# A change to a kernel

A Trainium2 kernel in raw Bass. Each change is traced through the code before it is run; then its result is given, and at the end why.

## The inputs

From the reference program:

~~~python
kernel_name = 'mk_flamingo_gated_d2_seqx_r2_3e72f8'
~~~

The reference program's inputs, by name, type and shape:

~~~text
x: float32 [2, 2048, 512]
ctx_1024: float32 [2, 154, 512]
mask_BxSxS2_ik0: int32 [2, 2048, 154]
g_xattn: float32 [2]
g_ffn: float32 [2]
L0_xattn_wq_w: float32 [512, 512]
L0_xattn_wk_w: float32 [512, 512]
L0_xattn_wv_w: float32 [512, 512]
L0_xattn_dense_w: float32 [512, 512]
L0_xattn_wq_b: float32 [512]
L0_xattn_wk_b: float32 [512]
L0_xattn_wv_b: float32 [512]
L0_xattn_dense_b: float32 [512]
L0_ffn_W1: float32 [512, 2048]
L0_ffn_b1: float32 [2048]
L0_ffn_W2: float32 [2048, 512]
L0_ffn_b2: float32 [512]
L1_xattn_Wq: float32 [512, 512]
L1_xattn_bq: float32 [512]
L1_xattn_Wk: float32 [512, 512]
L1_xattn_bk: float32 [512]
L1_xattn_Wv: float32 [512, 512]
L1_xattn_bv: float32 [512]
L1_xattn_qn_scale: float32 [512]
L1_xattn_qn_bias: float32 [512]
L1_xattn_kn_scale: float32 [512]
L1_xattn_kn_bias: float32 [512]
L1_xattn_vn_scale: float32 [512]
L1_xattn_vn_bias: float32 [512]
L1_xattn_Wo: float32 [512, 512]
L1_xattn_bo: float32 [512]
L1_ffn_w1: float32 [512, 2048]
L1_ffn_b1: float32 [2048]
L1_ffn_w2: float32 [2048, 512]
L1_ffn_b2: float32 [512]
~~~

## The kernel

This version passes the check below. Parts that the changes do not touch are left out, as marked.

~~~python
import concourse.bass as bass
from concourse import mybir
from concourse.alu_op_type import AluOpType as ALU
from contextlib import ExitStack
from dataclasses import dataclass
import math
import numpy as np
DT = mybir.dt
F32, F32R, BF16, F16, I32 = DT.float32, DT.float32r, DT.bfloat16, DT.float16, DT.int32
ACT = mybir.ActivationFunctionType
AX = mybir.AxisListType
B, S, D = 2, 2048, 512
KEYS, HEADS, DH = 154, 16, 32
INNER = 2048
P = 128
KT = D // P
MT = INNER // P
GH = P // DH
CHUNK = 512
QT = CHUNK // P
CPB = S // CHUNK
NCH = B * CPB
TAIL = KEYS - P
SLOT = 32
KPAD = P + SLOT
# ... lines 26 to 33 left out
T2, T8 = 2048, 8192
EARLY = 8 * T2
# ... lines 36 to 38 left out
KEYS_AT = 29 * T2
MIDDLE = 42 * T2
LATE = 67 * T2
LAST = 95 * T2
ODD = 103 * T2
def hi_lo_matmul(nc, out, lhs, rhs, first, last):
    passes = ((0, 0), (0, 1), (1, 0))
    for n, (a, b) in enumerate(passes):
        done = nc.tensor.matmul(out, lhs[a], rhs[b], start=first and n == 0,
                                stop=last and n == len(passes) - 1)
    return done
@dataclass
class Keys:
# ... lines 52 to 59 stand in the diff
    def __init__(self, nc, ctx, prefix):
        self.nc, self.ctx, self.prefix, self.sems = nc, ctx, prefix, []
# ... lines 62 to 75 left out
    def at(self, name, offset, shape, dt=F32):
        with ExitStack() as skip:
            if offset:
                skip.enter_context(self.nc.sbuf_tensor(f"{self.prefix}_{name}_skip", [P, offset // 4], F32))
            return skip.enter_context(self.nc.sbuf_tensor(f"{self.prefix}_{name}", shape, dt))
# ... lines 81 to 88 left out
def constants_phase(nc, ident, ident_bf, gates, ident_dram, gates_dram):
    with ExitStack() as ctx:
# ... lines 91 to 98 left out
        def _(act):
            act.wait_ge(loaded, 32)
            nc.scalar.activation(gates[:, :], gates[:, :], ACT.Tanh).then_inc(cast, 1)
            nc.scalar.activation(ident_bf[:, :], ident[:, :], ACT.Copy).then_inc(cast, 1)
class Front:
# ... lines 104 to 108 left out
        self.hi, self.lo, self.raw = ({x: place.at(f"{x}_{y}", o + T8 * i, [P, KT * D], dt)
                                       for x, o in base.items()}
                                      for i, y, dt in ((0, "hi", F32R), (1, "lo", F32R), (1, "raw", F32)))
# ... lines 112 to 121 left out
    def after(self, name, half=-1):
# ... lines 123 to 128 left out
    def round_hi(self, act, name):
        x = name.rstrip("01")
        act.wait_ge(self.loaded[name], 16)
        for a, b in self.parts[name]:
            self.nc.scalar.activation(self.hi[x][:, a:b], self.raw[x][:, a:b], ACT.Copy).then_inc(self.s_hi, 1)
    def take_lo(self, dve, name):
        x = name.rstrip("01")
        for i, (a, b) in enumerate(self.parts[name]):
            dve.wait_ge(self.s_hi, self.after(name, i))
            self.nc.vector.tensor_tensor(self.lo[x][:, a:b], self.raw[x][:, a:b],
                                         self.hi[x][:, a:b].bitcast(F32), ALU.subtract).then_inc(self.s_lo, 1)
def layer_phase(nc, pre, w, ident, ident_bf, gate, gate_f, norm, place, x_in, front, ahead, src,
                mid, dst):
    with ExitStack() as ctx:
        n = Named(nc, ctx, pre + "lay")
        at = place.at
# ... lines 145 to 152 stand in the diff
        ctx_v = [x[:, :].rearrange("p (b k c) -> p b k c", b=B, k=KT) for x in ctx_v]
        k_nat = at("k_nat", MIDDLE + 21 * T2, [P, 2 * B, D])
        v_nat = at("v_nat", LATE + 6 * T8, [P, B, D])
        kv_rows = at("kv_rows", LATE + 6 * T8 + 2 * T2, [P, 2, D])
        v_rows = at("v_rows", LATE + 3 * T8, [P, 2, D])
        k_all = at("k_all", LATE + 4 * T8, [P, B, KT, KPAD])
        pick_raw = at("pick_raw", MIDDLE + T2, [P, 2 * KT, P])
        qT0 = None if norm else [at(f"qT0_{x}", EARLY + i * T8, [P, KT, CHUNK], F32R)
                                 for i, x in enumerate(("hi", "lo"))]
        if norm:
# ... lines 163 to 173 stand in the diff
        qT1 = [at(f"qT1_{x}", MIDDLE + 5 * T2 + i * T8, [P, KT, CHUNK], F32R)
               for i, x in enumerate(("hi", "lo"))]
        p_main = at("p_main", MIDDLE + 13 * T2, [P, 2, GH, CHUNK])
        p_tail = at("p_tail", MIDDLE + 21 * T2, [P, KT, CHUNK])
        xT = [at(f"xT_{x}", LATE + i * T8, [P, KT, CHUNK], F32R) for i, x in enumerate(("hi", "lo"))]
        cT = xT
        c_sb = at("c_sb", LATE + 2 * T8, [P, 2, KT, CHUNK])
        s_sb = at("s_sb", LATE + 4 * T8, [P, CHUNK])
# ... lines 182 to 210 left out
        hold, gather = small("hold", [P, 1]), small("gather", [P, HEADS])
        q_col = small("q_col", [P, 2, KT])
# ... lines 213 to 220 left out
        bank = [n.ps(f"bank{i}", [P, 512]) for i in range(2)]
        score = n.ps("score", [P, GH + 2, 512])
        values, sums = score[:, GH, :], score[:, GH + 1, :]
# ... lines 224 to 226 left out
        kv_zeroed, kv_ps, kv_bias = n.sem("kv_zeroed"), n.sem("kv_ps"), n.sem("kv_bias")
        kv_st, kv_agg, kv_eps, kv_rs = (n.sem(s) for s in ("kv_st", "kv_agg", "kv_eps", "kv_rs"))
        k_col_done, k_norm, kT_ps, k_out = (n.sem(s) for s in ("k_col_done", "k_norm", "kT_ps", "k_out"))
        k_hi, bd_done, k_lo = n.sem("k_hi"), n.sem("bd_done"), n.sem("k_lo")
        v_scaled, v_ready, v_placed = n.sem("v_scaled"), n.sem("v_ready"), n.sem("v_placed")
# ... lines 232 to 238 left out
        q_ps, q_hi, q_lo = n.sem("q_ps"), n.sem("q_hi"), n.sem("q_lo")
        q_row, q_st, q_agg, q_eps, q_rs, q_norm = (n.sem(s) for s in
                                                   ("q_row", "q_st", "q_agg", "q_eps", "q_rs", "q_norm"))
        qT_ps, q_filled = n.sem("qT_ps"), n.sem("q_filled")
# ... lines 243 to 248 left out
        score_ps, exp_done = n.sem("score_ps"), n.sem("exp_done")
# ... lines 250 to 270 left out
        qT_of = lambda it: qT1 if norm or it % 2 else qT0
# ... lines 272 to 276 left out
        SEED0 = 4
        N_SEED = NM - SEED0
# ... lines 279 to 284 stand in the diff
                           (keys.v_main if u % 2 == 0 else v_nat)[:, (u - 4) // 2, :])
        kT_bank = lambda b, t: score[:, 2 + t // 2, :] if b == 0 else (values if t < 2 else sums)[:, :]
        @block.sync
        def _(sp):
# ... lines 289 to 308 left out
                    sp.dma_start(maskT_in[:, i, :], w["maskT"][it, i]).then_inc(maskT_in_sem[i], 16)
            def load_residual(i):
# ... lines 311 to 317 stand in the diff
                sp.dma_start(x_in[:, :, :], src_v[last]).then_inc(last_loaded, 16)
            def store(i):
# ... lines 320 to 326 left out
            def weights(m):
                if m < 2:
                    sp.wait_ge(q_ps, KT * NCH)
# ... lines 330 to 353 left out
            sp.dma_start(pick_raw[:, :, :], w["pick"]).then_inc(consts_in, 16)
            sp.dma_start(e_main[:, :, :], w["e_main"]).then_inc(consts_in, 16)
            sp.dma_start(e_tail[:, :], w["e_tail"]).then_inc(consts_in, 16)
            sp.dma_start(gather[:, :], w["gather"]).then_inc(consts_in, 16)
            sp.dma_start(gate_bias[:, :], w["bd_rows"]).then_inc(consts_in, 16)
            sp.dma_start(q_col[:, :, :], w["q_col"]).then_inc(consts_in, 16)
# ... lines 360 to 367 left out
            sp.wait_ge(kv_ps, 8)
# ... lines 369 to 415 left out
        def _(pool):
# ... lines 417 to 419 left out
            nc.gpsimd.memset(keys.v_tail[:, :, :, :], 0.0).then_inc(kv_zeroed, 1)
            nc.gpsimd.memset(keys.bd[:, :, :, :, :].bitcast(F32), 0.0).then_inc(kv_zeroed, 1)
# ... lines 422 to 434 left out
            def rstd_of(it, mv_done, eps_done, done, m, r, e):
                pool.wait_ge(mv_done, QT * it + QT)
                nc.gpsimd.tensor_tensor(r[:, :], m[:, :, 1], e, ALU.add).then_inc(eps_done, 1)
# ... lines 438 to 444 left out
            def add_bias(i, rows):
# ... lines 446 to 449 left out
                to = x_in if i == last else xg
                nc.gpsimd.tensor_tensor(to[:, :, :], to[:, :, :],
                                        rows[:, :].unsqueeze(1).broadcast_to([P, QT, D]),
                                        ALU.add).then_inc(xg_done, 1)
            def widen(it, ts):
                pool.wait_ge(recip_done, it + 1)
                for t in ts:
                    if KT * it + t >= RB:
                        pool.wait_ge(rT_ps, KT * it + t - RB + 1)
                    nc.gpsimd.tensor_copy(
                        r_wide[:, t % RB, :, :].rearrange("p q (j d) -> p (q j) d", j=GH),
                        rs[:, t, :, :].rearrange("p q j -> p (q j)").unsqueeze(2)
                        .broadcast_to([P, QT * GH, DH])).then_inc(widened, 1)
# ... lines 463 to 468 left out
            def kv_rstd_of(u):
                pool.wait_ge(kv_agg, u + 1)
                nc.gpsimd.tensor_scalar(kv_rstd[:, u:u + 1], kv_mv[:, u, 1:2], HEAD_LN_EPS, None,
                                        ALU.add).then_inc(kv_eps, 1)
# ... lines 473 to 476 left out
                x_rstd_of(0)
# ... lines 478 to 486 stand in the diff
            x_rstd_of(1)
# ... lines 488 to 523 left out
        def _(act):
# ... lines 525 to 530 left out
            def k_out_of(b):
                if norm:
                    act.wait_ge(k_col_done, 1)
                for t in range(KT):
                    act.wait_ge(kT_ps, b * KT + t // 2 * 2 + 2)
                    src = kT_bank(b, t)[:, (t % 2) * 256:(t % 2) * 256 + KPAD]
                    if norm:
                        nc.scalar.activation(k_all[:, b, t, :], src, ACT.Identity,
                                             scale=k_col[:, 0, t:t + 1],
                                             bias=k_col[:, 1, t:t + 1]).then_inc(k_out, 1)
                    else:
                        nc.scalar.activation(k_all[:, b, t, :], src, ACT.Copy,
                                             scale=float(DH) ** -0.5).then_inc(k_out, 1)
            def k_hi_of(b):
# ... lines 545 to 566 stand in the diff
                for k in ks:
                    act.wait_ge(xT_ps, KT * i + k + 1)
# ... lines 569 to 591 stand in the diff
                    act.wait_ge(c_out, KT * it)
# ... lines 593 to 595 left out
                nc.scalar.activation(max_banks(it, m).rearrange("p a (h k) -> p a h k", h=2),
                                     mask_add[:, m % QT, :].unsqueeze(1).unsqueeze(1)
                                     .broadcast_to([P, 2, 2, KEYS]), ACT.Copy).then_inc(seeded, 1)
# ... lines 599 to 607 left out
            def exps_tail(it):
                for t in range(KT):
                    act.wait_ge(score_ps, NS * it + t + 1)
                    if it:
                        act.wait_ge(p_used, KT * (it - 1) + t + 1)
                    nc.scalar.activation(p_tail[:, t, :], score[:, t, :], ACT.Exp).then_inc(exp_done, 1)
            def exps_main(it, t):
                if KT * it + t >= 2:
                    act.wait_ge(p_used, KT * it + t - 1)
                for j in range(GH):
                    act.wait_ge(score_ps, NS * it + KT + GH * t + j + 1)
                    nc.scalar.activation(p_main[:, t % 2, j, :], score[:, j, :], ACT.Exp)\
                        .then_inc(exp_done, 1)
            def c_evict(it, t):
# ... lines 622 to 624 left out
                nc.scalar.activation(c_sb[:, it % 2, t, :], values[:, :], ACT.Copy).then_inc(c_out, 1)
            def s_evict(it):
                act.wait_ge(p_used, KT * it + KT)
# ... lines 628 to 634 stand in the diff
                    act.wait_ge(q_ps, KT * (it + 2) + KT)
                for t in ts:
                    act.wait_ge(c_normed, KT * it + t + 1)
                    nc.scalar.activation(cT[0][:, t, :], c_sb[:, it % 2, t, :], ACT.Copy)\
                        .then_inc(cT_hi, 1)
            def weights_hi(m):
                for i, ready in enumerate((w1_in, w2_in)):
# ... lines 642 to 644 left out
            def relu_hi(u):
# ... lines 646 to 648 left out
                nc.scalar.activation(full[u % 2][:, :], hid[u % 2][:, :], ACT.Relu,
                                     bias=b1[:, u % MT:u % MT + 1]).then_inc(h_full, 1)
# ... lines 651 to 655 left out
            def gelu_ends(u):
# ... lines 657 to 659 left out
                nc.scalar.activation(grid[u % 2][:, :], full[u % 2][:, :], ACT.Identity,
                                     bias=grid_bias[:, 2:3]).then_inc(gridded, 1)
# ... lines 662 to 666 left out
                nc.scalar.activation(at_grid[u % AB][:, :], grid[u % 2][:, :], ACT.Gelu,
                                     bias=grid_bias[:, 0:1]).then_inc(ends, 1)
                nc.scalar.activation(at_next[u % 2][:, :], grid[u % 2][:, :], ACT.Gelu,
                                     bias=grid_bias[:, 1:2]).then_inc(ends, 1)
            def rounded_hi(u):
                act.wait_ge(added, u + 1)
                nc.scalar.activation(at_grid[u % AB][:, :], at_grid[u % AB][:, :], ACT.Identity,
                                     bias=grid_bias[:, 3:4]).then_inc(rounded, 1)
# ... lines 675 to 677 left out
                nc.scalar.activation(h[0][u % HB][:, :], at_grid[u % AB][:, :], ACT.Identity,
                                     bias=grid_bias[:, 4:5]).then_inc(h_hi, 1)
# ... lines 680 to 691 left out
            if not norm:
                q_front(0, (2,))
            k_bd_of(0, (2, 3))
            if not norm:
                q_front(0, (3,))
# ... lines 697 to 703 stand in the diff
            for it in range(NCH):
# ... lines 705 to 741 left out
                elif not it:
# ... lines 743 to 763 stand in the diff
            if norm:
# ... lines 765 to 803 left out
            if norm:
                rounded_hi(MT * NCH - 1)
                for q in range(QT):
                    act.wait_ge(y_bias, QT * last + q + 1)
                    nc.scalar.activation(y_at[:, q, :], y_at[:, q, :], ACT.Identity,
                                         bias=grid_bias[:, 3:4]).then_inc(y_up, 1)
                    act.wait_ge(y_up, q + 1)
                    nc.scalar.activation(y_at[:, q, :], y_at[:, q, :], ACT.Identity,
                                         bias=grid_bias[:, 4:5]).then_inc(y_round, 1)
        @block.vector
        def _(dve):
# ... lines 815 to 834 left out
            def maskT_front(it):
                for i, to in enumerate((mask_tail[:, :], mask_main[:, it % 2, :])):
                    dve.wait_ge(maskT_in_sem[i], 16 * it + 16)
                    if it and not i:
                        dve.wait_ge(score_ps, NS * (it - 1) + KT)
# ... lines 840 to 844 left out
            def seed_main(it, t):
                dve.wait_ge(maskT_done, 2 * it + 2)
                for j in range(GH - 1):
                    dve.wait_ge(exp_done, NS * it + GH * t + j + 1)
                    nc.vector.tensor_copy(score[:, j, :], mask_main[:, it % 2, :]).then_inc(dve_seeded, 1)
            def xT_front(i, ks=range(KT)):
                to, ps = (xT if i < NCH else xTf), (bank if i <= NCH else tr)
                for k in ks:
                    dve.wait_ge(xT_hi, KT * i + k + 1)
# ... lines 854 to 867 stand in the diff
                    nc.vector.tensor_tensor(qn[:, q, :], bank[q % 2][:, :], q_rows[:, :], ALU.add)\
                        .then_inc(q_row, 1)
                    dve.wait_ge(q_row, QT * it + q + 1)
# ... lines 871 to 876 left out
            def q_norm_apply(it):
                dve.wait_ge(q_rs, it + 1)
                for q in range(QT):
# ... lines 880 to 891 stand in the diff
                heads = max_banks(it if norm else 0, m).rearrange("p a (h k) -> p a h k", h=2)
                to = maxes[:, q, :].rearrange("p (j c) -> p j c", c=DH)[:, :, t]
                nc.vector.tensor_reduce(to, heads, AX.X, ALU.max).then_inc(max_done, 1)
            def c_back(it, ts):
                for t in ts:
# ... lines 897 to 899 left out
                    nc.vector.tensor_tensor(c, c, bank[t % 2][:, :], ALU.mult).then_inc(c_normed, 1)
# ... lines 901 to 903 left out
            def c_mult(it, ts):
                for t in ts:
                    c = c_sb[:, it % 2, t, :]
                    dve.wait_ge(rT_ps, KT * it + t + 1)
                    nc.vector.tensor_tensor(c, c, bank[t % 2][:, :], ALU.mult).then_inc(c_normed, 1)
# ... lines 909 to 911 left out
            def lo_of(it, t):
                dve.wait_ge(cT_hi, KT * it + t + 1)
                nc.vector.tensor_tensor(cT[1][:, t, :], c_sb[:, it % 2, t, :],
                                        cT[0][:, t, :].bitcast(F32), ALU.subtract).then_inc(cT_lo, 1)
# ... lines 916 to 920 left out
            def y_back(it, q):
# ... lines 922 to 924 left out
                to = (x_in if it == last else xg)[:, q, :]
                nc.vector.scalar_tensor_tensor(to, bank[q % 2][:, :], gate, to, ALU.mult, ALU.add).then_inc(y_done, 1)
# ... lines 927 to 944 left out
            def gelu_parts(u):
# ... lines 946 to 951 left out
                nc.vector.tensor_tensor(at_next[s][:, :], at_next[s][:, :], at_grid[u % AB][:, :],
                                        ALU.subtract).then_inc(slope, 1)
# ... lines 954 to 967 left out
            def rounded_lo(u):
                dve.wait_ge(h_hi, u + 1)
                nc.vector.scalar_tensor_tensor(h[1][u % HB][:, :], at_grid[u % AB][:, :], -ROUND_256,
                                               h[0][u % HB][:, :].bitcast(F32), ALU.add,
                                               ALU.subtract).then_inc(h_lo, 1)
            def y_plain(f):
# ... lines 974 to 976 left out
                for q in range(QT):
                    if f == last:
                        dve.wait_ge(h_row, q + 1)
                    nc.vector.scalar_tensor_tensor(xg[:, q, :], score[:, q, :], gate_f, xg[:, q, :],
                                                   ALU.mult, ALU.add).then_inc(yf_done, 1)
# ... lines 982 to 989 left out
            def y_rounded(f, q):
                dve.wait_ge(y_bias, QT * f + q + 1)
                nc.vector.tensor_scalar(y_at[:, q, :], y_at[:, q, :], ROUND_256, ROUND_256, ALU.add,
                                        ALU.subtract).then_inc(y_round, 1)
# ... lines 994 to 996 left out
                nc.vector.scalar_tensor_tensor(xg[:, q, :], y_at[:, q, :], gate_f, xg[:, q, :],
                                               ALU.mult, ALU.add).then_inc(yf_done, 1)
            def kv_evict(u):
# ... lines 1000 to 1003 left out
                dve.wait_ge(kv_ps, u + 1)
# ... lines 1005 to 1011 left out
            def k_normalise(u):
                dve.wait_ge(kv_rs, u + 1)
                nc.vector.tensor_scalar(k_nat[:, u, :], k_nat[:, u, :], kv_mv[:, u, 0:1],
                                        kv_rstd[:, u:u + 1], ALU.subtract, ALU.mult).then_inc(k_norm, 1)
            def v_normalise(i):
# ... lines 1017 to 1019 left out
                nc.vector.scalar_tensor_tensor(kv_to(u), kv_to(u), kv_mv[:, u, 0:1], v_rows[:, 0, :],
                                               ALU.subtract, ALU.mult).then_inc(v_scaled, 1)
                dve.wait_ge(v_scaled, i + 1)
# ... lines 1023 to 1034 stand in the diff
            if given:
                xT_front(0)
# ... lines 1037 to 1054 left out
            if norm:
# ... lines 1056 to 1062 left out
                q_norm_stats(0)
                norm_apply(1)
# ... lines 1065 to 1078 stand in the diff
                if not norm:
                    if m in (4, 8, 12, 15):
# ... lines 1081 to 1090 left out
            for it in range(last):
# ... lines 1092 to 1098 left out
                if norm:
# ... lines 1100 to 1108 left out
                    q_rows_front(it + 1, (2, 3))
                    q_norm_stats(it + 1)
# ... lines 1111 to 1119 stand in the diff
                    c_low(it - 1, (0, 1))
                elif it:
# ... lines 1122 to 1124 left out
                if it and norm:
                    c_low(it - 1, (2, 3))
# ... lines 1127 to 1137 stand in the diff
                    y_back(it - 1, 3)
                else:
# ... lines 1140 to 1220 left out
            if norm:
# ... lines 1222 to 1226 left out
                for q in range(QT + 1):
                    if q < QT:
                        dve.wait_ge(h_row, q + 1)
                        nc.vector.tensor_tensor(y_at[:, q, :], score[:, q, :], out_bias[:, :], ALU.add)\
                            .then_inc(y_bias, 1)
                    if q:
                        dve.wait_ge(y_round, QT * last + q)
                        nc.vector.scalar_tensor_tensor(xg[:, q - 1, :], y_at[:, q - 1, :], gate_f,
                                                       xg[:, q - 1, :], ALU.mult, ALU.add)\
                            .then_inc(yf_done, 1)
            else:
# ... lines 1238 to 1244 stand in the diff
                to = bank if i <= NCH else tr
                for k in ks:
# ... lines 1247 to 1257 left out
                    elif i:
                        pe.wait_ge(q_free, KT * (i - 1) + 3 + k)
# ... lines 1260 to 1265 left out
            def kv_part(u, k):
# ... lines 1267 to 1273 left out
                elif u > 5 and k == 0:
                    pe.wait_ge(q_free, u - 3)
# ... lines 1276 to 1278 left out
                if k == KT - 1:
                    done.then_inc(kv_ps, 1)
            def kT_front(b):
# ... lines 1282 to 1284 left out
                for t in range(KT):
                    to, at = kT_bank(b, t), (t % 2) * 256
                    nc.tensor.transpose(to[:, at:at + P], k_nat[:, 2 * b, t * P:(t + 1) * P], ident[:, :])
                    nc.tensor.transpose(to[:, at + P:at + KPAD],
                                        k_nat[0:SLOT, 2 * b + 1, t * P:(t + 1) * P],
                                        ident[0:SLOT, 0:SLOT]).then_inc(kT_ps, 1)
            def q_front(it, ts):
                if it == 0:
                    pe.wait_ge(s_lo, front.after("wq"))
# ... lines 1294 to 1300 stand in the diff
                        if norm:
                            lhs = [x[:, k, t * P:(t + 1) * P] for x in xT]
                            rhs = [x[:, k * D:(k + 1) * D] for x in wq]
                        else:
                            lhs = [x[:, k * D + t * P:k * D + (t + 1) * P] for x in wq]
                            rhs = [x[:, k, :] for x in xT]
                        done = hi_lo_matmul(nc, bank[t % 2][:, :], lhs, rhs, k == 0, k == KT - 1)
                    done.then_inc(q_ps, 1)
            def qT_front(it, ts):
                pe.wait_ge(q_norm, QT * it + QT)
                for t in ts:
                    if t >= 2:
                        pe.wait_ge(q_filled, KT * it + t - 1)
                    elif it >= 2:
                        pe.wait_ge(c_normed, KT * (it - 2) + t + 3)
                    for q in range(QT):
                        done = nc.tensor.transpose(bank[t % 2][:, q * P:(q + 1) * P],
                                                   qn[:, q, t * P:(t + 1) * P], ident[:, :])
                    done.then_inc(qT_ps, 1)
            def max_of(it, m):
# ... lines 1321 to 1324 left out
                if q == 0:
                    pe.wait_ge(q_hi, KT * it + t + 1)
                if seed:
                    pe.wait_ge(seeded, N_SEED * (it - 1) + m - SEED0 + 1)
                elif m >= 2:
                    pe.wait_ge(max_done, NM * it + m - 1)
                elif it:
                    pe.wait_ge(exp_done, NS * it)
# ... lines 1333 to 1339 stand in the diff
                        nc.tensor.matmul(to, ident_bf[:, :], mask_add[:, q, :].unsqueeze(1)
                                         .broadcast_to([P, 2, KEYS]), start=True, stop=False)
                    done = nc.tensor.matmul(to, qT_of(it)[0][:, t, q * P:(q + 1) * P],
                                            keys.bd[:, b, t, 2 * a:2 * a + 2, :],
                                            start=not norm, stop=True, skip_group_check=seed)
                done.then_inc(max_ps, 1)
            def neg_front(it):
# ... lines 1347 to 1351 left out
                for q in range(QT):
                    done = nc.tensor.transpose(sums[:, q * P:(q + 1) * P], maxes[:, q, :], ident[:, :])
# ... lines 1354 to 1384 stand in the diff
                        if i == 0:
                            if not norm:
# ... lines 1387 to 1391 left out
                        nc.tensor.matmul(score[:, j, :], k2[a][rows[j], b, t, 0:P], q2[c][rows[j], t, :],
                                         start=i == 0 and not norm, stop=False, skip_group_check=norm)
                for j in range(GH):
                    nc.tensor.matmul(score[:, j, :], pick[rows[j], t, :], negT[rows[j], :],
                                     start=False, stop=True, skip_group_check=norm).then_inc(score_ps, 1)
            def values_of(it, t):
                b = it // CPB
                pe.wait_ge(exp_done, NS * it + KT + GH * (t + 1))
                if KT * it + t:
                    pe.wait_ge(c_out, KT * it + t)
# ... lines 1402 to 1408 stand in the diff
                                     start=True, stop=False, skip_group_check=True)
                for j in range(GH):
                    head = GH * t + j
                    done = nc.tensor.matmul(values[DH * j:DH * (j + 1), :],
                                            keys.v_main[:, b, DH * head:DH * (head + 1)],
                                            p_main[:, t % 2, j, :], start=False, stop=True,
                                            skip_group_check=True)
# ... lines 1416 to 1422 left out
                if t == 0:
                    for g in range(KT):
                        done = nc.tensor.matmul(sums[DH * g:DH * (g + 1), :], e_tail[:, :],
                                                p_tail[:, g, :], start=False, stop=False,
                                                skip_group_check=True)
                done.then_inc(p_used, 1)
            def sums_front(it):
# ... lines 1430 to 1432 left out
                for q in range(QT):
                    done = nc.tensor.matmul(sums[:, q * HEADS:(q + 1) * HEADS],
                                            s_sb[:, q * P:(q + 1) * P], gather[:, :],
                                            start=True, stop=True)
                done.then_inc(sT_ps, 1)
            def recips(it, ts):
                for t in ts:
                    pe.wait_ge(widened, KT * it + t + 1)
                    if t < 2 and it == last - 1:
                        pe.wait_ge(h_full, t + 1)
# ... lines 1443 to 1449 stand in the diff
                        pe.wait_ge(c_normed, KT * it + t - 1)
                    for q in range(QT):
                        done = nc.tensor.transpose(bank[t % 2][:, q * P:(q + 1) * P],
# ... lines 1453 to 1455 left out
            def y_back(it, i):
# ... lines 1457 to 1463 left out
                elif k == 0 and norm and it + 2 < NCH:
                    pe.wait_ge(q_filled, KT * (it + 2) + q + 3)
# ... lines 1466 to 1605 left out
def flamingo_kernel(nc, d, out):
    with ExitStack() as ctx:
        sb = lambda name, shape, dt=F32: ctx.enter_context(nc.sbuf_tensor(name, shape, dt))
        ident, ident_bf = sb("ident", [P, P]), sb("ident_bf", [P, P], BF16)
        gates = sb("gates", [P, 4])
        streams = [nc.dram_tensor(f"stream{i}", [B * S, D], F32).ap() for i in range(3)]
# ... lines 1612 to 1620 left out
        for layer in range(2):
            pre = f"l{layer}_"
            to = streams[2] if layer == 0 else out
# ... lines 1624 to 1627 left out
def kernel(**inputs):
# ... lines 1629 to 1647 left out
    for j in range(GH):
        maskT[:, 0, SLOT * j:SLOT * j + TAIL] = mt[:, P:]
    d["maskT"] = maskT
    pick = np.zeros((P, 2 * KT, P), f32)
    e_main = np.zeros((P, KT, DH), f32)
    e_tail = np.zeros((P, DH), f32)
    gather = np.zeros((P, HEADS), f32)
# ... lines 1655 to 1666 stand in the diff
    for layer, names in enumerate((("wq_w", "wk_w", "wv_w", "dense_w", "wq_b", "wk_b", "wv_b", "dense_b"),
# ... lines 1668 to 1693 left out
~~~

## The check

Each version is built for the chip and then run in the instruction-level simulator with its race detector on. The run must end, and the outputs must be finite and agree with the reference within bounds. A version can fail by a data race, a semaphore race, a deadlock, NaN or inf, wrong values, a read of memory that it has not written, or a refusal by the build. The simulator fills memory that was never written with NaN and refuses most reads of bytes that still belong to an earlier tile.

## Change 1, to the kernel above

~~~diff
--- before.py
+++ after.py
@@ -52,8 +52,7 @@
     hi: object
     lo: object
     bd: object
-    tail_hi: object
-    tail_lo: object
+    tail: object
     v_main: object
     v_tail: object
 class Named:
@@ -145,8 +144,7 @@
         keys = Keys(at("k_hi", KEYS_AT, [P, B, KT, KPAD], F32R),
                     at("k_lo", KEYS_AT + 5120, [P, B, KT, KPAD], F32R),
                     at("k_bd", BD_AT, [P, B, KT, GH, KEYS], F32R),
-                    at("k_tail_hi", KEYS_AT + 10240, [P, B, KT, GH, SLOT], F32R),
-                    at("k_tail_lo", KEYS_AT + 14336, [P, B, KT, GH, SLOT], F32R),
+                    at("k_tail", KEYS_AT + 10240, [P, B, KT, SLOT]),
                     at("v_main", KEYS_AT + 18432, [P, B, D]),
                     at("v_tail", KEYS_AT + 22528, [P, B, KT, P]))
         ctx_v, wk_s, wv_s, wq, wd = (front.pair(x) for x in ("ctx", "wk", "wv", "wq", "wd"))
@@ -163,11 +161,12 @@
             qn = at("qn", EARLY, [P, QT, D])
             mask_main = at("mask_main", EARLY + 4 * T2, [P, 2, CHUNK], BF16)
             mask_tail = at("mask_tail", MIDDLE + 4 * T2, [P, CHUNK], BF16)
-            q_raw = at("q_raw", MIDDLE + 5 * T2 + T8, [P, KT, CHUNK])
             q_rows = at("q_rows", EARLY + 6 * T2, [P, D])
             maskT_in = at("maskT_in", EARLY + 7 * T2, [P, 2, CHUNK], I32)
             mask_in = at("mask_in", MASKS, [P, QT, KEYS], I32)
             mask_add = at("mask_add", MASKS + 2464, [P, QT, KEYS], BF16)
+        q_at = [KEYS_AT + 11264 + T2 * t for t in range(3)] + [EARLY + (5 if norm else 8) * T2]
+        q32 = [at(f"q32_{t}", o, [P, CHUNK]) for t, o in enumerate(q_at)]
         maxes = at("maxes", MIDDLE, [P, QT, P])
         pick = at("pick", MIDDLE + T2, [P, 2 * KT, P], F32R)
         negT = at("negT", MIDDLE + 3 * T2, [P, CHUNK], F32R)
@@ -279,6 +278,11 @@
         pair_of = lambda it, m: m % 2 if it == 0 or m < SEED0 else (m - 2) % 3
         pair_before = lambda m: m - 3 if m > SEED0 else None
         max_banks = lambda it, m: score[:, 2 * pair_of(it, m):2 * pair_of(it, m) + 2, 0:2 * KEYS]
+        group_of = lambda t, j: (t + j) % GH
+        V_RUNS = [(c, a, n) for c, runs in enumerate((((0, 1), (224, 3)), ((32, 2), (352, 1), (448, 1)),
+                                                      ((64, 3), (480, 1)), ((96, 4),))) for a, n in runs]
+        V_COPIES = len(V_RUNS)
+        v_tail_flat = keys.v_tail[:, :, :, :].rearrange("p b t c -> p b (t c)")
         own_rows = [slice(DH * j, DH * (j + 1)) for j in range(GH)]
         kv_bank = lambda u: score[:, u, :] if u < 4 else (values, sums, bank[0], bank[1])[u - 4][:, :]
         kv_to = lambda u: (k_nat[:, u, :] if u < 4 else
@@ -311,7 +315,7 @@
                 if i:
                     sp.wait_ge(stored, 16 * (i if i != NCH else last))
                 else:
-                    sp.wait_ge(v_placed, GH * B)
+                    sp.wait_ge(v_placed, V_COPIES * B)
                 sp.dma_start(xg[:, :, :], src_v[i] if i < NCH else mid_v[i - NCH]).then_inc(xg_loaded, 16)
             def load_last_residual():
                 sp.wait_ge(xT_ps, KT * (NCH + 1))
@@ -478,9 +482,6 @@
             if norm:
                 for u in range(4):
                     kv_rstd_of(u)
-            pool.wait_ge(kv_ps, 4)
-            nc.gpsimd.memset(keys.tail_hi[:, :, :, :, :].bitcast(F32), 0.0).then_inc(kv_zeroed, 1)
-            nc.gpsimd.memset(keys.tail_lo[:, :, :, :, :].bitcast(F32), 0.0).then_inc(kv_zeroed, 1)
             pool.wait_ge(consts_in, n_consts)
             nc.gpsimd.tensor_scalar(gate_bias[:, :], gate_bias[:, :], gate, None, ALU.mult)\
                 .then_inc(gate_bias_done, 1)
@@ -545,22 +546,28 @@
                 act.wait_ge(k_out, KT * b + KT)
                 nc.scalar.activation(keys.hi[:, b, :, :], k_all[:, b, :, :], ACT.Copy).then_inc(k_hi, 1)
             def k_bd_of(b, js):
-                act.wait_ge(kv_zeroed, 4)
+                act.wait_ge(kv_zeroed, 2)
                 act.wait_ge(k_out, KT * b + KT)
+                if js[0] == 0:
+                    nc.scalar.activation(keys.tail[:, b, :, :], k_all[:, b, :, P:KPAD], ACT.Copy)\
+                        .then_inc(bd_done, 1)
                 for j in js:
                     nc.scalar.activation(keys.bd[own_rows[j], b, :, j, :], k_all[own_rows[j], b, :, 0:KEYS],
                                          ACT.Copy).then_inc(bd_done, 1)
-                    nc.scalar.activation(keys.tail_hi[own_rows[j], b, :, j, :],
-                                         k_all[own_rows[j], b, :, P:KPAD], ACT.Copy).then_inc(bd_done, 1)
             def v_tail_of(b):
                 if norm:
                     act.wait_ge(v_ready, 2 * b + 2)
                 else:
                     act.wait_ge(kv_bias, 4 + 2 * b + 2)
-                for j in range(GH):
-                    v = v_nat[own_rows[j], b, :].rearrange("p (t g d) -> p t g d", t=KT, g=GH)
-                    nc.scalar.activation(keys.v_tail[own_rows[j], b, :, DH * j:DH * (j + 1)], v[:, :, j, :],
-                                         ACT.Copy).then_inc(v_placed, 1)
+                for c, at_col, runs in V_RUNS:
+                    if runs == 1:
+                        to, v = (x[own_rows[c], at_col:at_col + DH] for x in
+                                 (v_tail_flat[:, b, :], v_nat[:, b, :]))
+                    else:
+                        to, v = (x[own_rows[c], at_col:at_col + 96 * runs]
+                                 .rearrange("p (n s) -> p n s", s=96)[:, :, 0:DH]
+                                 for x in (v_tail_flat[:, b, :], v_nat[:, b, :]))
+                    nc.scalar.activation(to, v, ACT.Copy).then_inc(v_placed, 1)
             def xT_front(i, ks):
                 if i > NCH:
                     act.wait_ge(h_ps, MT * (i - NCH))
@@ -569,23 +576,18 @@
                     nc.scalar.activation((xT if i < NCH else xTf)[0][:, k, :],
                                          (bank if i <= NCH else tr)[k % 2][:, :], ACT.Copy)\
                         .then_inc(xT_hi, 1)
+            def q_fill(it, t):
+                act.wait_ge(qT_ps if norm else q_ps, KT * it + t + 1)
+                nc.scalar.activation(q32[t][:, :], bank[t % 2][:, :], ACT.Identity,
+                                     scale=q_col[:, 0, t:t + 1], bias=q_col[:, 1, t:t + 1])\
+                    .then_inc(q_filled, 1)
+            def q_hi_of(it, t):
+                act.wait_ge(q_filled, KT * it + t + 1)
+                nc.scalar.activation(qT_of(it)[0][:, t, :], q32[t][:, :], ACT.Copy).then_inc(q_hi, 1)
             def q_front(it, ts):
                 for t in ts:
-                    act.wait_ge(q_ps, KT * it + t + 1)
-                    nc.scalar.activation(qT_of(it)[0][:, t, :], bank[t % 2][:, :], ACT.Identity,
-                                         bias=q_col[:, 1, t:t + 1]).then_inc(q_hi, 1)
-            def q_raw_norm(it, t):
-                act.wait_ge(qT_ps, KT * it + t + 1)
-                nc.scalar.activation(q_raw[:, t, :], bank[t % 2][:, :], ACT.Identity,
-                                     scale=q_col[:, 0, t:t + 1], bias=q_col[:, 1, t:t + 1])\
-                    .then_inc(q_filled, 1)
-            def q_hi_norm(it, t):
-                act.wait_ge(q_filled, KT * it + t + 1)
-                nc.scalar.activation(qT1[0][:, t, :], q_raw[:, t, :], ACT.Copy).then_inc(q_hi, 1)
-            def q_front_norm(it, ts):
-                for t in ts:
-                    q_raw_norm(it, t)
-                    q_hi_norm(it, t)
+                    q_fill(it, t)
+                    q_hi_of(it, t)
             def seed_max(it, m):
                 if m == SEED0:
                     act.wait_ge(mask_done, it + 1)
@@ -628,7 +630,7 @@
                 if it:
                     act.wait_ge(sT_ps, it)
                 else:
-                    act.wait_ge(k_lo, (GH + 1) * B)
+                    act.wait_ge(k_lo, B)
                 nc.scalar.activation(s_sb[:, :], sums[:, :], ACT.Copy).then_inc(s_out, 1)
             def cT_back(it, ts):
                 if norm and it + 2 < NCH:
@@ -697,7 +699,7 @@
             k_hi_of(0)
             if norm:
                 act.wait_ge(zeroed, n_zero)
-                q_front_norm(0, range(KT))
+                q_front(0, range(KT))
             k_hi_of(1)
             k_bd_of(1, range(GH))
             act.wait_ge(pick_done, 2)
@@ -743,21 +745,21 @@
                     front.round_hi(act, "wd")
                 c_evict(it, 2)
                 if more and norm:
-                    q_front_norm(it + 1, (0,))
+                    q_front(it + 1, (0,))
                 if it:
                     cT_back(it - 1, (2, 3))
                 if more and norm:
-                    q_front_norm(it + 1, (1,))
+                    q_front(it + 1, (1,))
                 c_evict(it, 3)
                 if more and norm:
-                    q_raw_norm(it + 1, 2)
-                    q_raw_norm(it + 1, 3)
+                    q_fill(it + 1, 2)
+                    q_fill(it + 1, 3)
                 s_evict(it)
                 if more and norm:
                     for m in range(SEED0, NM):
                         seed_max(it + 1, m)
                         if m in (SEED0 + 1, SEED0 + 2):
-                            q_hi_norm(it + 1, m - SEED0 + 1)
+                            q_hi_of(it + 1, m - SEED0 + 1)
                 if it == last - 1:
                     weights_hi(0)
                     weights_hi(1)
@@ -854,14 +856,12 @@
                     nc.vector.tensor_tensor(to[1][:, k, :], ps[k % 2][:, :],
                                             to[0][:, k, :].bitcast(F32), ALU.subtract)\
                         .then_inc(xT_lo, 1)
-            def q_front(it, ts):
+            def q_low(it, ts):
                 for t in ts:
                     hi, lo = qT_of(it)
                     dve.wait_ge(q_hi, KT * it + t + 1)
-                    nc.vector.scalar_tensor_tensor(lo[:, t, :], bank[t % 2][:, :],
-                                                   q_col[:, 1, t:t + 1],
-                                                   hi[:, t, :].bitcast(F32), ALU.add,
-                                                   ALU.subtract).then_inc(q_lo, 1)
+                    nc.vector.tensor_tensor(lo[:, t, :], q32[t][:, :], hi[:, t, :].bitcast(F32),
+                                            ALU.subtract).then_inc(q_lo, 1)
             def q_rows_front(it, qs):
                 for q in qs:
                     dve.wait_ge(q_ps, QT * it + q + 1)
@@ -880,12 +880,6 @@
                     nc.vector.tensor_scalar(qn[:, q, :], qn[:, q, :], q_mv[:, q, 0:1],
                                             q_rstd[:, q:q + 1], ALU.subtract, ALU.mult)\
                         .then_inc(q_norm, 1)
-            def qT_front(it, ts):
-                for t in ts:
-                    dve.wait_ge(q_hi, KT * it + t + 1)
-                    nc.vector.tensor_tensor(qT1[1][:, t, :], q_raw[:, t, :],
-                                            qT1[0][:, t, :].bitcast(F32), ALU.subtract)\
-                        .then_inc(q_lo, 1)
             def max_of(it, m):
                 t, q = m // QT, m % QT
                 dve.wait_ge(max_ps, NM * it + m + 1)
@@ -1023,12 +1017,6 @@
                 nc.vector.scalar_tensor_tensor(kv_to(u), kv_to(u), kv_rstd[:, u:u + 1], v_rows[:, 1, :],
                                                ALU.mult, ALU.add).then_inc(v_ready, 1)
             def k_lo_of(b):
-                for j in range(GH):
-                    dve.wait_ge(bd_done, 2 * GH * b + 2 * j + 2)
-                    nc.vector.tensor_tensor(keys.tail_lo[own_rows[j], b, :, j, :],
-                                            k_all[own_rows[j], b, :, P:KPAD],
-                                            keys.tail_hi[own_rows[j], b, :, j, :].bitcast(F32),
-                                            ALU.subtract).then_inc(k_lo, 1)
                 dve.wait_ge(k_hi, b + 1)
                 nc.vector.tensor_tensor(keys.lo[:, b, :, :], k_all[:, b, :, :],
                                         keys.hi[:, b, :, :].bitcast(F32), ALU.subtract).then_inc(k_lo, 1)
@@ -1065,14 +1053,14 @@
                 q_norm_apply(0)
                 kv_evict(4)
                 kv_evict(5)
-                qT_front(0, range(KT))
+                q_low(0, range(KT))
             else:
-                q_front(0, (0, 1))
+                q_low(0, (0, 1))
                 norm_stats(1)
-                q_front(0, (2,))
+                q_low(0, (2,))
                 norm_apply(1)
-                q_front(0, (3,))
-            dve.wait_ge(kv_zeroed, 4)
+                q_low(0, (3,))
+            dve.wait_ge(kv_zeroed, 2)
             dve.wait_ge(ones_set, 1)
             for m in range(NM):
                 max_of(0, m)
@@ -1111,9 +1099,9 @@
                     seed_main(it, 3)
                     q_norm_apply(it + 1)
                 else:
-                    q_front(it + 1, (0, 1))
+                    q_low(it + 1, (0, 1))
                     norm_stats(it + 2)
-                    q_front(it + 1, (2, 3))
+                    q_low(it + 1, (2, 3))
                     norm_apply(it + 2)
                 if it and norm:
                     c_mult(it - 1, (2, 3))
@@ -1127,11 +1115,11 @@
                 elif it:
                     c_back(it - 1, (2, 3))
                 if norm:
-                    qT_front(it + 1, (0, 1))
+                    q_low(it + 1, (0, 1))
                 for m in range(NM):
                     max_of(it + 1, m)
                     if m in (6, 9) and norm:
-                        qT_front(it + 1, (m // 3,))
+                        q_low(it + 1, (m // 3,))
                     if it and m in (7, 11, 14):
                         y_back(it - 1, (m - 6) // 4)
                 if it:
@@ -1238,7 +1226,7 @@
                 y_plain(last)
         @block.tensor
         def _(pe):
-            q_free = q_filled if norm else q_lo
+            q_free = q_filled
             def xT_front(i, ks):
                 if i >= made:
                     pe.wait_ge(x_norm, QT * (i - made) + QT)
@@ -1294,7 +1282,7 @@
                 pe.wait_ge(xT_lo, KT * it + KT)
                 for t in ts:
                     if t >= 2:
-                        pe.wait_ge(q_row if norm else q_lo, KT * it + t - 1)
+                        pe.wait_ge(q_row if norm else q_filled, KT * it + t - 1)
                         if norm and it >= 2:
                             pe.wait_ge(c_normed, KT * (it - 2) + t - 1)
                     for k in range(KT):
@@ -1333,7 +1321,7 @@
                 elif m:
                     pe.wait_ge(k_out, KT)
                 if m == 0 and it % CPB == 0:
-                    pe.wait_ge(bd_done, 2 * GH * (b + 1))
+                    pe.wait_ge(bd_done, (GH + 1) * (b + 1))
                 for a in range(2):
                     to = max_banks(it if norm else 0, m)[:, a, :].rearrange("p (h k) -> p h k", h=2)
                     if norm and not seed:
@@ -1354,31 +1342,33 @@
                 done.then_inc(neg_ps, 1)
             def scores_tail(it):
                 b = it // CPB
-                hi, lo = qT_of(it)
-                pe.wait_ge(q_lo, KT * it + KT)
-                if it % CPB == 0:
-                    pe.wait_ge(k_lo, (GH + 1) * (b + 1))
-                for t in range(KT):
-                    kt = [x[:, b, t].rearrange("p j k -> p (j k)") for x in (keys.tail_hi, keys.tail_lo)]
-                    hi_lo_matmul(nc, score[:, t, :], kt, [hi[:, t, :], lo[:, t, :]], True, False)
+                pe.wait_ge(q_filled, KT * it + KT)
                 if norm:
                     pe.wait_ge(maskT_done, 2 * it + 1)
                     for t in range(KT):
                         for c in range(GH):
                             nc.tensor.matmul(score[own_rows[c], t, :], ident_bf[own_rows[t], own_rows[t]],
-                                             mask_tail[own_rows[t], :], start=False, stop=False,
+                                             mask_tail[own_rows[t], :], start=True, stop=False,
                                              skip_group_check=True)
+                for t in range(KT):
+                    for j in range(GH):
+                        nc.tensor.matmul(score[own_rows[group_of(t, j)], t, :],
+                                         keys.tail[own_rows[j], b, t, :], q32[t][own_rows[j], :],
+                                         start=not norm, stop=False, skip_group_check=True)
             def scores_tail_max(it):
                 pe.wait_ge(neg_done, it + 1)
                 if it == 0:
                     pe.wait_ge(pick_done, 2)
                 for t in range(KT):
                     nc.tensor.matmul(score[:, t, :], pick[:, KT + t, :], negT[:, :], start=False,
-                                     stop=True).then_inc(score_ps, 1)
+                                     stop=True, skip_group_check=True).then_inc(score_ps, 1)
             def scores_main(it, t):
                 b = it // CPB
                 rows = [slice(DH * j, DH * (j + 1)) for j in range(GH)]
                 q2 = qT_of(it)
+                pe.wait_ge(q_lo, KT * it + t + 1)
+                if t == 0 and it % CPB == 0:
+                    pe.wait_ge(k_lo, b + 1)
                 k2 = (keys.hi, keys.lo)
                 for i, (a, c) in enumerate(((0, 0), (0, 1), (1, 0))):
                     for j in range(GH):
@@ -1402,7 +1392,7 @@
                 else:
                     pe.wait_ge(kv_bias, 8)
                 if t == 0 and it % CPB == 0:
-                    pe.wait_ge(v_placed, GH * (b + 1))
+                    pe.wait_ge(v_placed, V_COPIES * (b + 1))
                 for j in range(GH):
                     own = slice(DH * j, DH * (j + 1))
                     nc.tensor.matmul(values[own, :], keys.v_tail[:, b, t, own], p_tail[:, t, :],
@@ -1443,7 +1433,7 @@
                     elif norm and it + 2 < NCH:
                         pe.wait_ge(q_row, KT * (it + 2) + t + 1)
                     elif t < 2 and it + 2 < NCH:
-                        pe.wait_ge(q_lo, KT * (it + 2) + t + 3)
+                        pe.wait_ge(q_filled, KT * (it + 2) + t + 3)
                     elif t < 2:
                         pe.wait_ge(y_done, QT * (it - 1) + 3 + t)
                     else:
@@ -1655,12 +1645,12 @@
     for t in range(KT):
         e_main[:, t, t] = 1.0
         for j in range(GH):
-            own = slice(DH * j, DH * (j + 1))
+            c = (t + j) % GH
             pick[DH * j + t, t, :] = 1.0
-            pick[DH * j + t, KT + t, own] = 1.0
+            pick[DH * j + t, KT + t, DH * c:DH * (c + 1)] = 1.0
             pick[ONES_COL, KT + t, DH * j + TAIL:DH * (j + 1)] = -BIG
             gather[DH * j + t, GH * t + j] = 1.0
-            gather[DH * t + KT + j, GH * t + j] = 1.0
+            gather[DH * t + KT + c, GH * t + j] = 1.0
     for j in range(GH):
         e_tail[DH * j:DH * (j + 1), KT + j] = 1.0
     d |= {"pick": pick, "e_main": e_main, "e_tail": e_tail, "gather": gather}
~~~

### Trace

1. Hunks in order.
   - `Keys`: `tail_hi`/`tail_lo` become one F32 `tail`.
   - SBUF: `k_tail` at KEYS_AT+10240, `q_raw` gone, and four F32 `q32_t` tiles.
   - Helpers: `group_of`, `V_RUNS`, `V_COPIES`, `v_tail_flat`. SP waits `v_placed` at `V_COPIES * B`.
   - Pool: the two tail memsets and `wait_ge(kv_ps, 4)` go.
   - ACT: `kv_zeroed` 2, a tail copy, V copies by run, `q_fill`/`q_hi_of`, `s_evict` on `k_lo` B, renamed calls.
   - DVE: `q_low` replaces two functions, `k_lo_of` shrinks, renamed calls.
   - PE: `q_free` is `q_filled`, a new `bd_done` count, `scores_tail` in 32x32 tiles, `q_lo` and `k_lo` waits in `scores_main`, and `recips` on `q_filled`.
   - Host: `pick` and `gather` follow the rotation.

2. Bytes. `k_tail` is 2·4·32·4 = 1024, so it covers KEYS_AT+10240..11264. `q32_0..2` end at 11264+6144 = 17408, below `v_main` at 18432. For norm, `q32_3` takes EARLY+5·T2..6·T2: `qn` ends at 4·T2, `mask_main` (2·512·2 = 2048) at 5·T2, and `q_rows` starts at 6·T2. Without norm, `q32_3` starts at EARLY+8·T2, where `qT0` (two T8) ends. No printed live tile is hit. BD_AT and MASKS are left out.

3. Does an early q fill overwrite front weights still in use? The old memsets covered KEYS_AT+10240..18432 after only `kv_ps >= 4`, so nothing needed past the K projections lives there. In norm, `k_hi_of(0)` precedes `q_front(0, ...)` on ACT and needs `k_out`, thus `kT_ps`, whose transposes read the projected keys. In the plain layer the first fills lie in omitted lines, but `k_bd_of(0, (2, 3))` stands between those for t=2 and 3. For norm's `q32_3`, the plain layer's `qT0` lo already wrote that area at the same stage. The plain layer's EARLY+8·T2 before time zero of the loop cannot be closed from print.

4. Zeroing. The Pool increments left are `v_tail` and `bd`, two; ACT and DVE wait for 2. The new `tail` needs no zeros: `k_all[:, b, :, P:KPAD]` writes all 128 partitions, 4 blocks, 32 columns. That closes.

5. `bd_done`. A batch gives 1 tail + 4 bd = 5 if `js[0] == 0` occurs once; `range(GH)` for b=1 does so, and b=0's first call is left out but its visible part is `(2, 3)`. PE waits 5 at it=0 and 10 at it=4 in `max_of`, m=0. `scores_tail` comes later on PE, so `keys.tail` is ready.

6. V placement. Head (t,j) must sit in quadrant c=(t+j)%4 at flat column 128t+32j. c=0: 0, 224, 320, 416, matching (0,1),(224,3). c=1: 32, 128, 352, 448, matching (32,2),(352,1),(448,1). c=2: 64, 160, 256, 480. c=3: 96, 192, 288, 384. Largest slice ends: 224+288 = 512 and 96+384 = 480, in bounds. Copies: 2+3+2+1 = 8. SP waits 16, PE waits 8(b+1). The other blocks of `v_tail` stay zero from the Pool memset, so a K=128 matmul picks only quadrant c.

7. Host maps. `scores_tail` puts row group j, key block t into quadrant c. `pick[DH*j+t, KT+t, DH*c:...]` adds that head's negated maximum to quadrant c. For t=1, j=3, c is 0, the same in both. `e_tail` sums quadrant c to row KT+c of block g; `gather[DH*t+KT+c, GH*t+j]` reads it back. The padding line uses every quadrant and stays valid. `e_main` is unchanged. Values agree.

8. PSUM flags. In the plain layer each bank t × quadrant gets one matmul with `start=True`, 32 rows, 512 columns. In norm the mask matmul with `start=True` writes that whole quadrant, and the score matmul adds with `start=False`. The `pick` matmul adds over set bits. The PSUM page says `first_mm` clears per bank × quadrant, so starts in other quadrants do no harm.

9. Do different row tiles meet in a bank? Bank t takes rows j=0..3, each in another quadrant. The Trainium skill's PSUM page quotes a vendor warning against different row tiles in one bank at once, but measures the error for one bank × quadrant. In norm the mask of bank 0, quadrant 1 comes from row tile 0 and the score from row tile 1, one same-quadrant pair. Between them stand the masks of banks 1 to 3, and row tile 1 itself carries four of them. For bank 3 the scores of banks 0 to 2, 12 matmuls, stand between. Overlap looks unlikely, but some risk remains.

10. Operands: `keys.tail` and `q32` are both F32, K=32, M=32, N=512, starts at 0/32/64/96. The output is one bank. Legal.

11. Is `q32[t]` overwritten while read? Norm: `q_fill(it+1, 0)` follows `c_evict(it, 2)`, which follows the exponentials of it, whose `score_ps` comes after `scores_tail(it)` on PE; matmuls complete in order. DVE's `q_low(it, t)` is covered by `scores_main`'s `pe.wait_ge(q_lo, KT * it + t + 1)`; `q32[3]` is refilled only after `c_evict(it, 3)`. At it=0: fill 1 needs `q_lo` 2, held by main t=1. At it=6 the same holds with 24 added.

12. Plain layer: `qT_of` is double-buffered, `q32` is not. The ACT call of `q_front(it+1)` in the loop is left out. If it follows `exps_tail(it)`, then `score_ps` covers PE, and `neg_done` covers DVE, since `q_low(it)` precedes the maxima on a strict FIFO. Its place relative to `scores_tail(it)` is not printed. DVE's `q_low(it + 1, (0, 1))` stands in loop it, after all maxima of it, which agrees with that order.

13. Does `qT1[1]`, formerly aliased to `q_raw`, get overwritten early? `q_low(it+1, t)` waits `q_hi`, which for t=0,1 follows `c_evict(it, 2)` (main t≤2 done) and for t=2,3 follows `c_evict(it, 3)`. Closed.

14. Bank release. `q_fill` is now the only plain-layer reader of the q projection in `bank[t % 2]`, since `q_low` reads `q32`. So `q_filled` is the right wait in `q_front`, `kv_part` (3 and 4 for u=6, 7) and `recips`. ACT's own read of `q32` in `q_hi_of` waits `q_filled` KT·it+t+1.

15. `scale=q_col[:, 0, t:t + 1]` is now used in the plain layer. Would column 0 hold ones there? The host lines that fill `q_col` are left out. The whole tensor is loaded by one DMA, so it is not unwritten.

16. `s_evict` waits `k_lo` 2 before writing `s_sb`, which overlaps `k_all`; each `k_lo_of` now increments once. `scores_main` waits b+1. `k_lo_of` lost its `bd_done` wait, but reads only `k_all` and `keys.hi` behind `k_hi`. No cycle arises, as these waits became weaker or moved later, and `q_hi_of` waits only for ACT's own earlier `q_fill`.

17. Weighing: counts, layout rotation and bytes agree. The riskiest new access is PE's read of `q32` against the next `q_fill`, closed in norm by `act.wait_ge(score_ps, ...)` in `exps_tail`. Open are the plain layer's unseen call place, its `q_col` scale and row-tile overlap. No printed line leads to a failure, so the forecast is a pass.

Verdict before the run: it passes the check (chance of passing: 73 in 100).

### Result

The version failed with a data race.

~~~text
PsumBankConflict: PSUM bank conflict (core 0): PE WRITE(l1_lay_score) and the earlier PE WRITE(l1_lay_score) both use PSUM bank 2, partitions 32-63, and nothing orders them: the earlier instruction is PE instruction #6014 and engine PE is only synchronized with PE instructions through #6000. PSUM collision: two Tensor Engine matmuls from different row tiles (stationary operands at SBUF partitions 0 and 32, tiling mode 32x32) write the same PSUM bank quadrant (partitions 32-63 and 32-63) without ordering. The PE array runs different row tiles of one tiling mode concurrently; on trn2 this is NRT error 1004 (PSUM_COLLISION) at 4 or more fp32 columns per matmul and silently wrong sums at 1-2 columns.
Prior Instruction I-17674 :  PE Matmult out=[dt.float32@l1_lay_score_set+98304:[[3072, 32], [1, 512]]] in=[dt.bfloat16@l1_at_mask_tail_set:[[512, 32], [1, 512]], dt.bfloat16@ident_bf_set:[[128, 32], [1, 32]]] start_tensor_calc=True stop_tensor_calc=False tile_size=(32, 32) tile_position=(0, 32) 
Current Instruction I-17690 :  PE Matmult out=[dt.float32@l1_lay_score_set+98304:[[3072, 32], [1, 512]]] in=[dt.float32@l1_at_q32_0_set+16384:[[512, 32], [1, 512]], dt.float32@l1_at_k_tail_set+8192:[[256, 32], [1, 32]]] start_tensor_calc=False stop_tensor_calc=False tile_size=(32, 32) tile_position=(32, 32) 
~~~

## Trying a fix

Step 9 named this pair and left it as a risk. In `l1_lay_score` bank 2, partitions 32-63, the earlier `mask_tail` matmul is `tile_position=(0, 32)`; the `q32_0` matmul is `(32, 32)`. Each quadrant's mask must come from its score's row tile `j`.

~~~diff
--- before.py
+++ after.py
@@ -1347,7 +1347,8 @@
                     pe.wait_ge(maskT_done, 2 * it + 1)
                     for t in range(KT):
-                        for c in range(GH):
-                            nc.tensor.matmul(score[own_rows[c], t, :], ident_bf[own_rows[t], own_rows[t]],
-                                             mask_tail[own_rows[t], :], start=True, stop=False,
+                        for j in range(GH):
+                            nc.tensor.matmul(score[own_rows[group_of(t, j)], t, :],
+                                             ident_bf[own_rows[j], own_rows[j]],
+                                             mask_tail[own_rows[j], :], start=True, stop=False,
                                              skip_group_check=True)
                 for t in range(KT):
~~~

Mask and score matmuls of a bank quadrant now both use row tile `j`, so queue order suffices. For each `t`, `group_of` still visits all four quadrants once, and counts and bytes stay. The host repeats `mt[:, P:]` in every 32-row slot of `maskT`, so mask values should not change. The later `pick` matmul spans all rows, as before. Hidden faults in the plain layer's unseen `q_col` scale or fill order remain the main risk. Chance of passing: 84 in 100.

The patched version passed the check.

The run confirms that one row tile per bank quadrant for mask and score satisfies the race detector, and that the outputs agree; the patched version was not run on a chip. The patch cures the fault without an added wait. It gives up no part of the change, and all twelve mismatched quadrants are covered by the one loop. The forecast's worry about the plain layer's `q_col` scale and fill order brought no failure. The bank in the message is PSUM bank 2, which is `score[:, 0, :]`, the first bank of `l1_lay_score` and the trace's bank 0, not the tensor's own bank 2. The lines that build `mask_tail` from `maskT_in` are left out, so that every 32-row slot holds the same mask values rests on the host lines and on this run.

## Why change 1 failed

The deciding rule is in the message and in the Trainium skill's PSUM page: row tiles of one tiling mode run concurrently, and two of them must not write one bank quadrant unordered. Before the change the mask lines were protected because the other tail writers were K=128 matmuls.

The PSUM page measured error 1004 for this class, so a chip is exposed. Whether this pair, 16 instructions apart, overlaps there is not run.

The trace in hindsight. Step 9 went wrong. It found the pair, then set it aside because other matmuls stand between. Distance in issue order was taken for ordering, although no wait separates the two loops. The Trainium skill's TensorE page says that matmuls on different row tiles overlap, and its PSUM page leaves the ordering of such writes to software.

Step 9 also worked out only one pair. Each bank of `score[:, t, :]` has three mismatched quadrants (`j != t`), twelve in all, and bank 0 alone has quadrants 1, 2 and 3. Setting `own_rows[t]` beside `own_rows[j]` for one `t` showed it before the run.

Step 17 then ranked this as a leftover risk and forecast a pass. Its sentence that no printed line leads to a failure is false, since both loops of `scores_tail` are printed, and the read of `q32` that it called the riskiest new access was not what failed. Steps 6 and 7 hold: the V placement and the host maps follow the same rotation, and the patched version's values agree.

To carry over. When matmuls are split into 32-row tiles, list the row tile of every writer of each PSUM bank quadrant. Writes to one quadrant from two different row tiles of one tiling mode need something that orders them, such as a wait, and for the race detector matmuls that merely stand in between do not order them. Giving both writers the same row tile removes the need.
